# A change to a kernel

A Trainium2 kernel in raw Bass. Each change is traced through the code before it is run; then its result is given, and at the end why.

## The inputs

From the reference program:

~~~python
kernel_name = 'mk_seq_preln_d1_jaxref_r4_a006e2'
~~~

The reference program's inputs, by name, type and shape:

~~~text
L0_attn_x: float32 [2, 2048, 256]
L0_attn_wq: float32 [256, 256]
L0_attn_bq: float32 [256]
L0_attn_wk: float32 [256, 256]
L0_attn_bk: float32 [256]
L0_attn_wv: float32 [256, 256]
L0_attn_bv: float32 [256]
L0_attn_wo: float32 [256, 256]
L0_attn_bo: float32 [256]
L0_attn_w3d: float32 [3, 256]
L0_attn_b3d: float32 [3]
L0_ffn_gate_w: float32 [8, 256]
L0_ffn_gate_bias: float32 [8]
L0_ffn_w1: float32 [8, 256, 256]
L0_ffn_w3: float32 [8, 256, 256]
L0_ffn_w2: float32 [8, 256, 256]
L0_ffn_sw1: float32 [512, 256]
L0_ffn_sw3: float32 [512, 256]
L0_ffn_sw2: float32 [256, 512]
~~~

## The kernel

This version passes the check below. Parts that the changes do not touch are left out, as marked.

~~~python
import concourse.bass as bass
from concourse import mybir
from contextlib import ExitStack
P = 128
NB, S, D = 2, 2048, 256
NT = NB * S // P
TB = S // P
GT = 4
GB = TB // GT
KC = D // P
MW = D + 4
# ... lines 12 to 19 stand in the diff
NS = 512
MC = NS // P
NSLOT = NT * TOPK + NX - 1
N_CHOSEN = 21
RW = D + 6
# ... lines 25 to 32 left out
i32 = mybir.dt.int32
# ... lines 34 to 36 left out
AX = mybir.AxisListType
# ... lines 38 to 41 left out
def attention_and_experts(nc, x, wv, bv, woT, bo, w3dT, b3d, gateT, gate_bias, wT, sw13T, sw2T, out):
    x_v = x.rearrange("b (t p) d -> p (b t) d", p=P)
    out_v = out.rearrange("b (t p) d -> p (b t) d", p=P)
    xs = nc.dram_tensor("slots_in", (NSLOT * P, RW), f32, kind="Internal").ap()
    ys = nc.dram_tensor("token_out", ((TOPK * NT + NSLOT) * P, D), f32, kind="Internal").ap()
# ... lines 47 to 49 left out
    X = outer.enter_context(nc.sbuf_tensor("X", [P, NT, RW], f32))
    st1 = outer.enter_context(nc.sbuf_tensor("st1", [P, NT, 6], f32))
    with ExitStack() as ctx:
        def sb(name, shape, dt=f32):
            return ctx.enter_context(nc.sbuf_tensor(name, shape, dt))
        def sem(name):
            return ctx.enter_context(nc.semaphore(name))
        w3_raw = sb("w3_raw", [P, KC, MW - D])
        mean_of = sb("mean_of", [P, P])
        wst = sb("wst", [P, KC, 6])
        wmv = sb("wmv", [P, KC, 2])
        M_hi = sb("M_hi", [P, KC, MW], f32r)
        M_lo = sb("M_lo", [P, KC, MW], f32r)
        bv_col = sb("bv_col", [P, KC])
        bv_all = sb("bv_all", [P, KC, P])
# ... lines 65 to 71 stand in the diff
        no_row = sb("no_row", [P, NSLOT])
        one_zero = sb("one_zero", [P, TB, 2])
        st = sb("st", [P, TB, 6])
        mv = sb("mv", [P, TB, 2])
        std = sb("std", [P, TB])
        rstd = sb("rstd", [P, TB])
# ... lines 78 to 94 stand in the diff
        QT = sb("QT", [P, S], f32r)
        KTh = sb("KTh", [P, S], f32r)
        KTl = sb("KTl", [P, S], f32r)
        E = sb("E", [P, TRI])
        rden = sb("rden", [P, GT])
        with ExitStack() as first:
            def early(name, shape):
# ... lines 102 to 115 stand in the diff
        s_zero = sem("s_zero")
        s_wv = sem("s_wv")
        s_wo = sem("s_wo")
        s_w3 = sem("s_w3")
        s_bcol = sem("s_bcol")
        s_b3 = sem("s_b3")
        s_bo = sem("s_bo")
# ... lines 123 to 126 left out
        s_w3c = sem("s_w3c")
        s_Mps = sem("s_Mps")
        s_const = sem("s_const")
        s_cps = sem("s_cps")
        s_bv = sem("s_bv")
        s_shift = sem("s_shift")
# ... lines 133 to 135 left out
        s_st = sem("s_st")
# ... lines 137 to 139 left out
        s_T = sem("s_T")
        s_xth = sem("s_xth")
        s_xtl = sem("s_xtl")
        s_vps = [sem(f"s_vps{i}") for i in range(2)]
        s_voh = sem("s_voh")
        s_pos = sem("s_pos")
# ... lines 146 to 154 stand in the diff
        s_dist = sem("s_dist")
        s_exp = sem("s_exp")
        s_eh = sem("s_eh")
        s_eh_act = sem("s_eh_act")
# ... lines 159 to 164 left out
        def off(kt):
            return sum(S - P * k for k in range(kt))
        def block_of(Q, kt):
            q0 = max(P * kt, GT * P * Q)
            w = GT * P * (Q + 1) - q0
            at = off(kt) + q0 - P * kt
            return E[:, at:at + w], q0, w
        blocks = [(Q, kt) for Q in range(GB) for kt in range(GT * Q + GT)]
        NBLK = len(blocks)
        halves = [range(0, GB // 2), range(GB // 2, GB)]
        sq_blocks = [(Q, kt) for half in halves for kt in range(GT * half[-1] + GT)
                     for Q in range(max(kt // GT, half[0]), half[-1] + 1)]
        N_HI_POOL = blocks.index((halves[1][0], 0))
# ... lines 178 to 183 stand in the diff
        @block.sync
        def _(sp):
            for b in range(NB):
                for g in range(GB):
                    n = b * GB + g
                    if b > 0:
                        sp.wait_ge(s_x[g], 16 * b)
                    sp.dma_start(X[:, n * GT:(n + 1) * GT, 0:D], x_v[:, n * GT:(n + 1) * GT, :]).then_inc(s_x[g], 16)
            sp.wait_ge(s_const, 11)
            for i in range(0, NSLOT, 9):
                w = min(9, NSLOT - i)
                sp.dma_start(xs_p[:, i:i + w, :], blank[:, :].unsqueeze(1).to_broadcast([P, w, RW]))\
                  .then_inc(s_zero, 16)
            sp.wait_ge(s_zero, 128)
            sp.dma_start(xs_p[:, :, HOME:HOME + 1], no_row[:, :].unsqueeze(2), allow_slow_non_contiguous=True)\
              .then_inc(s_zero, 16)
            sp.wait_ge(s_zero, 144)
# ... lines 201 to 207 stand in the diff
            pool.memset(one_zero[:, :, 0], 1.0).then_inc(s_const, 1)
            pool.memset(one_zero[:, :, 1], 0.0).then_inc(s_const, 1)
            pool.memset(blank[:, :], 0.0).then_inc(s_const, 1)
            pool.iota(no_row[:, :], pattern=[[P, NSLOT]], base=TOPK * NT * P, channel_multiplier=1,
                      allow_small_or_imprecise_dtypes=True).then_inc(s_const, 1)
            pool.wait_ge(s_const, 9)
            pool.memset(blank[:, FIRST:FIRST + 1], -1.0).then_inc(s_const, 1)
            pool.affine_select(out=ident[:, :], in_=ident[:, :], compare_op=ALU.not_equal, fill=1.0, base=0,
                               pattern=[[-1, P]], channel_multiplier=1).then_inc(s_const, 1)
# ... lines 217 to 224 stand in the diff
                            .then_inc(s_xc, 1)
                def diagonal(kt):
                    blk = E[:, off(kt):off(kt) + P]
                    pool.wait_ge(s_e2, b * NBLK + sq_blocks.index((kt // GT, kt)) + 1 + NQ)
                    pool.affine_select(out=blk, in_=blk, compare_op=ALU.is_ge, fill=1.0e30, base=0,
                                       pattern=[[1, P]], channel_multiplier=-1).then_inc(s_diag, 1)
                    pool.wait_ge(s_diag, 2 * (b * TB + kt) + 1)
                    pool.affine_select(out=blk, in_=blk, compare_op=ALU.not_equal, fill=0.0, base=0,
                                       pattern=[[1, P]], channel_multiplier=-1).then_inc(s_diag, 1)
                def high_part(n):
                    blk, _, w = block_of(*blocks[n])
                    pool.wait_ge(s_exp, b * NBLK + n + 1)
# ... lines 237 to 248 stand in the diff
                    diagonal(kt)
                for n in range(NE, N_HI_POOL):
                    high_part(n)
        @block.scalar
        def _(act):
            act.dma_start(wv_raw[:, :, :], wv.rearrange("(c p) n -> p c n", c=KC)).then_inc(s_wv, 16)
            act.dma_start(woT_raw[:, :, :], woT.rearrange("(c p) n -> p c n", c=KC)).then_inc(s_wo, 16)
            act.dma_start(w3_raw[:, :, 0:3], w3dT.rearrange("(c p) n -> p c n", c=KC)).then_inc(s_w3, 16)
            act.dma_start(bv_col[:, :], bv.rearrange("(c p) -> p c", c=KC), allow_slow_non_contiguous=True)\
               .then_inc(s_bcol, 16)
            act.dma_start(b3_all[:, :], b3d.rearrange("(a n) -> a n", a=1).to_broadcast([P, 3])).then_inc(s_b3, 16)
            act.dma_start(bo_all[:, :], bo.rearrange("(a n) -> a n", a=1).to_broadcast([P, D])).then_inc(s_bo, 16)
            act.wait_ge(s_const, 11)
            for b in range(NB):
                def deviation(g0, n):
                    tiles = slice(g0 * GT, (g0 + n) * GT)
                    act.wait_ge(s_mv, TB * b + (g0 + n) * GT)
                    act.activation(std[:, tiles], mv[:, tiles, 1], ACT.Sqrt, bias=eps_col[:, 0:1]).then_inc(s_std, n)
                def group_hi(g):
# ... lines 268 to 279 stand in the diff
                    if g + 1 < GB:
                        group_hi(g + 1)
                        if b == 0:
                            deviation(g + 1, 1)
                    act.wait_ge(s_rstd, b * GB + g + 1)
                    for j in range(GT):
                        t = g * GT + j
# ... lines 287 to 303 stand in the diff
                    act.wait_ge(s_eb, b * NBLK + n + 1)
                    act.activation(E_hi[:, n % NE, 0:w], blk, ACT.Copy).then_inc(s_eh_act, 1)
                rows = n = 0
# ... lines 307 to 312 stand in the diff
                    rows += GT * half[-1] + GT
                    act.wait_ge(s_dist, b * NROW + rows)
                    for Q in half:
                        for kt in range(GT * Q + GT):
                            blk = block_of(Q, kt)[0]
                            act.activation(blk, blk, ACT.Exp, scale=-SCALE).then_inc(s_exp, 1)
# ... lines 319 to 324 left out
        def _(dve):
            dve.sem_inc(s_xtl, 2 * KC)
            dve.sem_inc(s_vol, GT)
            dve.sem_inc(s_e2, NQ)
            dve.sem_inc(s_x1, 2 * GT)
            def statistics(b, t):
                if t < TB:
                    if t % GT == 0:
                        dve.wait_ge(s_x[t // GT], 16 * b + 16)
                    dve.bn_stats(st[:, t, :], tile_of(X, b * TB + t)).then_inc(s_st, 1)
                if t >= 1:
                    dve.wait_ge(s_st, b * TB + t)
                    dve.bn_aggr(mv[:, t - 1, :], st[:, t - 1, :]).then_inc(s_mv, 1)
            def first_statistics(g):
                for t in range(g * GT, g * GT + GT):
                    if t == g * GT:
                        dve.wait_ge(s_x[g], 16)
                    dve.bn_stats(st[:, t, :], tile_of(X, t)).then_inc(s_st, 1)
                for t in range(g * GT, g * GT + GT):
                    dve.wait_ge(s_st, t + 1)
                    dve.bn_aggr(mv[:, t, :], st[:, t, :]).then_inc(s_mv, 1)
            def over_std(b, g0, n):
                tiles = slice(g0 * GT, (g0 + n) * GT)
                dve.wait_ge(s_std, b * GB + g0 + n)
                dve.reciprocal(rstd[:, tiles], std[:, tiles]).then_inc(s_rstd, n)
            def group_lo(b, g):
                for c in range(KC):
                    dve.wait_ge(s_xth, KC * (b * GB + g) + c + 1)
                    dve.tensor_tensor(XT_lo[:, g % 2, c, :], T_ps[g % 2][c][:, :],
                                      XT_hi[:, g % 2, c, :].bitcast(f32), ALU.subtract).then_inc(s_xtl, 1)
            dve.wait_ge(s_const, 11)
# ... lines 356 to 362 left out
            for c in range(KC):
                dve.wait_ge(s_wmv, c + 1)
                dve.tensor_scalar(wv_raw[:, c, :], wv_raw[:, c, :], wmv[:, c, 0:1], None, ALU.subtract)\
                   .then_inc(s_wc, 1)
            first_statistics(0)
# ... lines 368 to 376 stand in the diff
            first_statistics(1)
            for c in range(KC):
                dve.wait_ge(s_chi, c + 1)
# ... lines 380 to 385 stand in the diff
                        first_statistics(g + 1)
                    if g + 1 < GB:
                        group_lo(b, g + 1)
                        if b == 0:
                            over_std(0, g + 1, 1)
                    if b == 0 and g == 0:
                        dve.wait_ge(s_b3, 16)
                    dve.wait_ge(s_rstd, b * GB + g + 1)
                    for j in range(GT):
                        t = g * GT + j
                        dve.wait_ge(s_voh, b * TB + t + 1)
                        dve.scalar_tensor_tensor(out=pos[:, t, :], in0=V_ps[j][:, D:D + 3], scalar=rstd[:, t:t + 1],
                                                 in1=b3_all[:, :], op0=ALU.mult, op1=ALU.add).then_inc(s_pos, 1)
# ... lines 399 to 465 stand in the diff
                    dve.tensor_scalar(blk, Q_ps[n % NQ][:, 0:w], 0.0, None, ALU.max).then_inc(s_e2, 1)
                def finish(Q, j):
                    t = b * TB + GT * Q + j
                    n = GT * Q + j
                    if j < GT - 1:
                        dve.wait_ge(s_acc, b * (GT - 1) * GB + (GT - 1) * Q + j + 1)
                    else:
                        dve.wait_ge(s_eb, b * NBLK + blocks.index((Q, GT * Q + j)) + 1 + NE)
                    dve.reciprocal(rden[:, j:j + 1], O_ps[Q % 2][j][:, D:D + 1]).then_inc(s_rd, 1)
                    dve.wait_ge(s_rd, b * TB + n + 1)
                    dve.wait_ge(s_xc, t + 1)
                    dve.scalar_tensor_tensor(out=tile_of(X, t), in0=O_ps[Q % 2][j][:, 0:D], scalar=rden[:, j:j + 1],
                                             in1=tile_of(X, t), op0=ALU.mult, op1=ALU.add).then_inc(s_x1, 1)
                    dve.wait_ge(s_x1, t + 1 + 2 * GT)
                    dve.bn_stats(st1[:, t, :], tile_of(X, t))
                def split_lo(n):
                    blk, _, w = block_of(*blocks[n])
# ... lines 483 to 486 left out
                    dve.tensor_tensor(E_lo[:, n % NE, 0:w], blk, E_hi[:, n % NE, 0:w].bitcast(f32),
                                      ALU.subtract).then_inc(s_el, 1)
                for n, (Q, kt) in enumerate(blocks):
                    split_lo(n)
                    if b + 1 < NB and 0 <= n - N_STAT <= TB:
                        statistics(b + 1, n - N_STAT)
                    if Q > 0 and kt < GT - 1:
                        finish(Q - 1, kt)
                        if kt == GT - 2:
                            finish(Q - 1, kt + 1)
                for j in range(GT):
                    finish(GB - 1, j)
                    if b + 1 < NB and j == 1:
                        group_lo(b + 1, 0)
                if b + 1 < NB:
                    over_std(b + 1, 0, GB)
        @block.tensor
        def _(pe):
            pe.sem_inc(s_eb, NE)
            pe.wait_ge(s_const, 11)
            def group_transpose(b, g):
                G = b * GB + g
                pe.wait_ge(s_x[g], 16 * b + 16)
                for c in range(KC):
                    pe.wait_ge(s_xtl, KC * G + c + 1)
                    for j in range(GT):
                        mm = pe.transpose(T_ps[g % 2][c][:, j * P:(j + 1) * P],
                                          X[:, G * GT + j, c * P:(c + 1) * P], ident[:, :])
                    mm.then_inc(s_T, 1)
            def values(b, g, tiles):
                G = b * GB + g
# ... lines 518 to 523 stand in the diff
                        hi, lo = XT_hi[:, g % 2, c, tok], XT_lo[:, g % 2, c, tok]
                        pe.matmul(out, hi, M_hi[:, c, :], start=(c == 0), stop=False)
                        pe.matmul(out, hi, M_lo[:, c, :], start=False, stop=False)
                        mm = pe.matmul(out, lo, M_hi[:, c, :], start=False, stop=(c == KC - 1))
                    mm.then_inc(s_vps[j % 2], 1)
# ... lines 529 to 531 left out
            for ci in range(KC):
                for cd in range(KC):
                    mm = pe.matmul(M_ps[ci][:, 0:D], wv_raw[:, cd, ci * P:(ci + 1) * P], woT_raw[:, cd, :],
                                   start=(cd == 0), stop=(cd == KC - 1))
# ... lines 536 to 549 stand in the diff
                        values(b, 0, range(2))
                        pe.wait_ge(s_x1, b * TB + 2 * GT)
                        group_transpose(b, 1)
                        values(b, 0, range(2, GT))
                    else:
# ... lines 555 to 591 stand in the diff
                        group_transpose(b + 1, 0)
                    pe.wait_ge(s_el, b * NBLK + n + 1)
                    q0 = max(kt, GT * Q)
                    for qt in range(q0, GT * Q + GT):
                        j = qt - GT * Q
                        if kt == 0:
                            pe.wait_ge(s_x1, b * TB + GT * Q + j + 1)
                        cols = slice((qt - q0) * P, (qt - q0 + 1) * P)
                        pe.matmul(O_ps[Q % 2][j][:, 0:D + 2], E_hi[:, n % NE, cols], VO[:, kt, 0:D + 2],
                                  start=(kt == 0), stop=False)
                        pe.matmul(O_ps[Q % 2][j][:, 0:D], E_hi[:, n % NE, cols], VO[:, kt, D + 2:VW],
                                  start=False, stop=False)
                        mm = pe.matmul(O_ps[Q % 2][j][:, 0:D + 2], E_lo[:, n % NE, cols], VO[:, kt, 0:D + 2],
                                       start=False, stop=(kt == qt))
                        if kt == qt and j < GT - 1:
                            mm.then_inc(s_acc, 1)
                    mm.then_inc(s_eb, 1)
    with ExitStack() as ctx:
        def sb(name, shape, dt=f32):
            return ctx.enter_context(nc.sbuf_tensor(name, shape, dt))
        def sem(name):
            return ctx.enter_context(nc.semaphore(name))
        ident = sb("ident2", [P, P])
# ... lines 615 to 644 left out
        before = sb("before", [P, P], bf16)
        ones_b = sb("ones_b", [P, P], bf16)
        one8 = sb("one8", [P, NX])
        n_i = sb("n_i", [P, NX], i32)
        n_j = sb("n_j", [P, NX], i32)
# ... lines 650 to 654 left out
        expert = sb("expert", [P, NSLOT], i32)
        def whole_and_low(name, shape):
            with nc.sbuf_tensor(name + "_raw", shape, f32) as raw:
# ... lines 658 to 663 left out
        with nc.sbuf_tensor("W_hi", [P, KC, NX, 3 * D], f32r) as W_hi:
            with nc.sbuf_tensor("W_raw", [P, KC, NX, 3 * D], f32) as W_raw:
                pass
            with nc.sbuf_tensor("W_lo", [P, KC, NX, 3 * D], f32r) as W_lo:
# ... lines 668 to 670 left out
        with ExitStack() as first:
            def early(name, shape, dt=f32):
                return first.enter_context(nc.sbuf_tensor(name, shape, dt))
            XN = early("XN2", [P, 2, GT, D])
            sg = early("sg", [P, 2, GT * P])
            lgT = sg
            h_hi = early("h_hi", [P, 2, GT * P], f32r)
            with nc.sbuf_tensor("hf", [P, 2, GT * P], f32) as hf:
                pass
            h_lo = early("h_lo", [P, 2, GT * P], f32r)
            XT_hi = early("XT2_hi", [P, 2, KC, GT * P], f32r)
            XT_lo = early("XT2_lo", [P, 2, KC, GT * P], f32r)
        XS = sb("XS", [P, 4, RW])
        XSN = sb("XSN", [P, 2, D])
# ... lines 685 to 692 left out
        bank = [ctx.enter_context(nc.psum_tensor(f"bank{i}", [P, 512], f32)) for i in range(8)]
        TL_ps, L_ps, LT_ps, C_ps = (bank[0:2], bank[2:4]), bank[4:6], bank[6:8], bank[6:8]
        gs_ps = bank[7][:, 256:256 + NX]
        T_ps, G_ps, U_ps, Z_ps = bank[0:2], bank[2:4], bank[4:6], bank[6:8]
        XT_ps, S_ps, HT_ps, Y_ps = bank[0:2], bank[2:4], bank[4:6], bank[6:8]
        s_const = sem("f_const")
# ... lines 699 to 708 left out
        s_T = sem("f_T")
# ... lines 710 to 766 left out
        def _(sp):
# ... lines 768 to 775 left out
            sp.wait_ge(s_T, N_T + KC * HALF)
# ... lines 777 to 790 left out
            for g in range(NG):
                for t in range(g * GT, g * GT + GT):
                    sp.wait_ge(s_y, t + 1)
                    sp.dma_start(out_v[:, t, :], X[:, t, 0:D]).then_inc(s_out, 16)
            sp.wait_ge(s_out, 16 * NT)
        @block.gpsimd
        def _(pool):
            def const(ins):
                ins.then_inc(s_const, 1)
# ... lines 800 to 813 left out
            pool.wait_ge(s_const, 11)
# ... lines 815 to 824 left out
            def scatter(t, k):
                pool.indirect_dma_start(out=xs,
                                        out_offset=bass.IndirectOffsetOnAxis(ap=slot[k][:, t:t + 1], axis=0),
                                        in_=X[:, t, :], in_offset=None).then_inc(s_sc[t // GT], 16)
# ... lines 829 to 839 left out
            def meta_of(i):
# ... lines 841 to 843 left out
                pool.tensor_tensor(home[:, i:i + 1], back[:, i:i + 1], row[:, HOME:HOME + 1], ALU.add).then_inc(s_meta, 1)
# ... lines 845 to 867 left out
        def _(act):
            act.sem_inc(s_ys, 2)
            act.wait_ge(s_const, 13)
            act.wait_ge(s_gate, 32)
            act.activation(gate_hi[:, :, :], gate_raw[:, :, :], ACT.Copy).then_inc(s_whi, 1)
            def logits_hi(G, v):
                for c in range(KC):
                    act.wait_ge(s_T, G * KC + c + 1)
                    act.activation(XT_hi[:, v, c, :], TL_ps[v][c][:, :], ACT.Copy).then_inc(s_xth, 1)
            def logits_copy(G, v):
                act.wait_ge(s_lps, G + 1)
                act.activation(lgT[0:NX, v, :], L_ps[v][0:NX, :], ACT.Copy).then_inc(s_lc, 1)
# ... lines 880 to 882 left out
            act.activation(std[:, :], mv[:, :, 1], ACT.Sqrt, bias=eps_col[:, 0:1]).then_inc(s_std, 1)
# ... lines 884 to 889 left out
            def group_hi(G):
                for c in range(KC):
                    act.wait_ge(s_T, N_T + KC * G + c + 1)
                    act.activation(XT_hi[:, place(G), c, :], T_ps[c][:, :], ACT.Copy).then_inc(s_xth, 1)
# ... lines 894 to 898 left out
            def chunk_hi(n):
# ... lines 900 to 902 left out
                act.activation(h_hi[:, n % 2, :], hf[:, n % 2, :], ACT.Copy).then_inc(s_hh, 1)
            def shared(groups):
                for G in groups:
                    for n in range(MC * G, MC * G + MC):
# ... lines 907 to 910 left out
                        if n < KC * NX:
                            act.activation(W_hi[:, n % KC, n // KC, :], W_raw[:, n % KC, n // KC, :],
                                           ACT.Copy).then_inc(s_wrh, 1)
# ... lines 914 to 950 left out
        def _(dve):
# ... lines 952 to 956 left out
            dve.wait_ge(s_const, 13)
# ... lines 958 to 962 left out
            def logits_lo(G, v):
                for c in range(KC):
                    dve.wait_ge(s_xth, G * KC + c + 1)
                    dve.tensor_tensor(XT_lo[:, v, c, :], TL_ps[v][c][:, :], XT_hi[:, v, c, :].bitcast(f32),
                                      ALU.subtract).then_inc(s_xtl, 1)
# ... lines 968 to 982 left out
            dve.tensor_copy(X[:, :, MEAN], mv[:, :, 0]).then_inc(s_cols, 1)
            dve.tensor_copy(X[:, :, RSTD], rstd[:, :]).then_inc(s_cols, 1)
# ... lines 985 to 990 left out
            def group_lo(G):
                for c in range(KC):
                    dve.wait_ge(s_xth, KC * (NG + G) + c + 1)
                    dve.tensor_tensor(XT_lo[:, place(G), c, :], T_ps[c][:, :], XT_hi[:, place(G), c, :].bitcast(f32),
                                      ALU.subtract).then_inc(s_xtl, 1)
# ... lines 996 to 999 left out
            step = [0]
            def done(ins):
                step[0] += 1
                ins.then_inc(s_r, 1)
                dve.wait_ge(s_r, step[0])
# ... lines 1005 to 1152 left out
        def _(pe):
# ... lines 1154 to 1158 left out
            def logits_transpose(G, v):
                for c in range(KC):
                    pe.wait_ge(s_xtl, G * KC + c + 1)
                    for j in range(GT):
                        mm = pe.transpose(TL_ps[v][c][:, j * P:(j + 1) * P], X[:, G * GT + j, c * P:(c + 1) * P],
                                          ident[:, :])
                    mm.then_inc(s_T, 1)
            def logits(G, v):
# ... lines 1167 to 1170 left out
                for c in range(KC):
                    mm = three(L_ps[v][0:NX, :], gate_hi[:, c, :], gate_lo[:, c, :], XT_hi[:, v, c, :],
                               XT_lo[:, v, c, :], c == 0, c == KC - 1)
                mm.then_inc(s_lps, 1)
            def turn_logits(v):
                for j in range(GT):
                    mm = pe.transpose(LT_ps[v][:, j * NX:(j + 1) * NX], lgT[0:NX, v, j * P:(j + 1) * P],
# ... lines 1178 to 1182 left out
            for c in range(KC):
                mm = pe.matmul(gs_ps, ones_f[:, :], gate_raw[:, c, :], start=(c == 0), stop=(c == KC - 1))
# ... lines 1185 to 1196 left out
            def group_transpose(G):
                pe.wait_ge(s_xn, N_XN + GT * G + GT)
                for c in range(KC):
                    pe.wait_ge(s_xtl, N_XTL + KC * (G - 1) + c + 1)
                    for j in range(GT):
                        mm = pe.transpose(T_ps[c][:, j * P:(j + 1) * P], XN[:, place(G), j, c * P:(c + 1) * P],
                                          ident[:, :])
                    mm.then_inc(s_T, 1)
            def products(n):
# ... lines 1206 to 1209 left out
                for w, bk, s_ready in ((0, G_ps, s_g), (NS, U_ps, s_u)):
                    rows = slice(w + m * P, w + (m + 1) * P)
                    for c in range(KC):
                        mm = three(bk[n % 2][:, :], sw13_hi[:, c, rows], sw13_lo[:, c, rows],
                                   XT_hi[:, place(G), c, :], XT_lo[:, place(G), c, :], c == 0, c == KC - 1)
                    mm.then_inc(s_ready, 1)
            def outputs(n):
                G, m = n // MC, n % MC
                pe.wait_ge(s_hl, n + 1)
                for j in range(GT):
# ... lines 1220 to 1222 left out
                    mm = three(Z_ps[j // 2][:, (j % 2) * D:(j % 2 + 1) * D], h_hi[:, n % 2, tok],
# ... lines 1224 to 1256 left out
            def transpose_tokens(i, v, slot4, k4):
                pe.wait_ge(s_sn, i + 1)
                pe.wait_ge(s_xsl, i + 1)
                for c in range(KC):
                    mm = pe.transpose(XT_ps[v][:, c * P:(c + 1) * P], XSN[:, i % 2, c * P:(c + 1) * P], ident[:, :])
                mm.then_inc(s_xsT, 1)
            def gate_up(i, v, q):
# ... lines 1264 to 1266 left out
                for c in range(KC):
                    mm = three(S_ps[v][:, :], XST_hi[:, v, c, :], XST_lo[:, v, c, :], w[c][0], w[c][1],
                               c == 0, c == KC - 1)
                mm.then_inc(s_s1, 1)
            def transpose_hidden(i, v):
                pe.wait_ge(s_hr, i + 3)
                pe.wait_ge(s_hTl, i + 1)
                for c in range(KC):
                    mm = pe.transpose(HT_ps[v][:, c * P:(c + 1) * P], hr[:, v, c * P:(c + 1) * P], ident[:, :])
                mm.then_inc(s_hT, 1)
            def down(i, v, q):
# ... lines 1278 to 1280 left out
                for c in range(KC):
                    mm = three(Y_ps[v][:, 0:D], hT_hi[:, v, c, :], hT_lo[:, v, c, :], w[c][0], w[c][1],
# ... lines 1283 to 1322 left out
~~~

## The check

Each version is built for the chip and then run in the instruction-level simulator with its race detector on. The run must end, and the outputs must be finite and agree with the reference within bounds. A version can fail by a data race, a semaphore race, a deadlock, NaN or inf, wrong values, a read of memory that it has not written, or a refusal by the build. The simulator fills memory that was never written with NaN and refuses most reads of bytes that still belong to an earlier tile.

## Change 1, to the kernel above

~~~diff
--- before.py
+++ after.py
@@ -12,8 +12,11 @@
 VW = 2 * D + 2
 TRI = sum(S - P * k for k in range(TB))
 KR = 32
+NR = 2 * KR
+ONE_Q, ONE_K = 27, 29
 NQ = 4
-N_FQ, N_FKH, N_POS = 30, 34, 45
+N_H, N_LH, N_LL, N_FQ, N_POS = 2, 4, 7, 14, 15
+N_ACT = 11
 NE = 8
 NG = NT // GT
 NX, TOPK = 8, 2
@@ -65,7 +68,10 @@
         bo_all = sb("bo_all", [P, D])
         b3_all = sb("b3_all", [P, 3])
         shift = sb("shift", [P, D])
-        one_f = sb("one_f", [1, P])
+        w3_sq = sb("w3_sq", [P, KC, 3])
+        reach = sb("reach", [P, 3])
+        most = sb("most", [P, 2])
+        part = sb("part", [P, 2])
         ident = sb("ident", [P, P])
         eps_col = sb("eps_col", [P, 1])
         blank = sb("blank", [P, RW])
@@ -78,17 +84,15 @@
         VO = sb("VO", [P, TB, VW], f32r)
         pos = sb("pos", [P, TB, 3])
         pmax = sb("pmax", [P, 1])
-        pmax_row = sb("pmax_row", [1, 1])
         pbits = sb("pbits", [P, 1], i32)
         magic = sb("magic", [P, 1])
         hsum = sb("hsum", [P, TB, 3])
-        h = sb("h", [P, TB, 3])
         l = sb("l", [P, TB, 3])
-        lh = sb("lh", [P, TB, 3], f32r)
+        terms = sb("terms", [P, TB, 9])
         t3 = sb("t3", [P, TB, 3])
         t3b = sb("t3b", [P, TB, 3])
-        nrm = sb("nrm", [P, 2, TB])
-        nrm_hi = sb("nrm_hi", [P, 2, TB], f32r)
+        nrm = sb("nrm", [P, TB, 2])
+        nrm2 = sb("nrm2", [P, TB, 2, 2])
         with ExitStack() as first:
             XT_hi = first.enter_context(nc.sbuf_tensor("XT_hi", [P, 2, KC, GT * P], f32r))
             XT_lo = first.enter_context(nc.sbuf_tensor("XT_lo", [P, 2, KC, GT * P], f32r))
@@ -102,14 +106,15 @@
                 return first.enter_context(nc.sbuf_tensor(name, shape, f32))
             wv_raw = early("wv_raw", [P, KC, D])
             woT_raw = early("woT_raw", [P, KC, D])
-            FQ = early("FQ", [P, TB, P])
-            FKh = early("FKh", [P, TB, P])
-            FKl = early("FKl", [P, TB, P])
+            FQ = early("FQ", [P, TB, 2, KR])
+            FK = early("FK", [P, TB, 2, KR])
         E_hi = sb("E_hi", [P, NE, 512], f32r)
         E_lo = sb("E_lo", [P, NE, 512], f32r)
         bank = [ctx.enter_context(nc.psum_tensor(f"a_bank{i}", [P, 512], f32)) for i in range(8)]
         T_ps, V_ps = (bank[0:2], bank[6:8]), bank[2:6]
-        M_ps, c_ps, w3_ps, turn_ps, spread_ps = bank[2:4], bank[4], bank[5], bank[0], bank[1]
+        M_ps = bank[2:4]
+        c_ps, w3_ps, reach_ps = bank[4][:, 0:D], bank[5][:, 0:3], bank[5][:, 4:7]
+        F_ps = bank[4:8]
         O_ps = (bank[0:4], bank[4:8])
         Q_ps = bank[0:4]
         s_x = [sem(f"s_x_group{g}") for g in range(GB)]
@@ -146,9 +151,16 @@
         s_vol = sem("s_vol")
         s_fz = sem("s_fz")
         s_f = sem("s_f")
-        s_pt = sem("s_pt")
+        s_c = sem("s_c")
+        s_w3q = sem("s_w3q")
+        s_rps = sem("s_rps")
+        s_reach = sem("s_reach")
+        s_part = sem("s_part")
+        s_magic = sem("s_magic")
+        s_fka = sem("s_fka")
         s_ft = sem("s_ft")
         s_fr = sem("s_fr")
+        s_frd = sem("s_frd")
         s_q = sem("s_q")
         s_e2 = sem("s_e2")
         s_diag = sem("s_diag")
@@ -178,6 +190,13 @@
         AHEAD = 3
         N_STAT = NBLK - 6 - TB
         NROW = sum(GT * half[-1] + GT for half in halves)
+        TURNS = [("Q", 0), ("K", 0), ("Q", 1), ("K", 1), ("Q", 2), ("Q", 3), ("K", 2), ("K", 3)]
+        N_FIRST = 3
+        LOW_BY_DVE = 1
+        def copied_by_act(n):
+            return sum((2 if kind == "K" else 1) - (m == LOW_BY_DVE) for m, (kind, _) in enumerate(TURNS[:n]))
+        def columns(g):
+            return slice(g * GT * P, (g + 1) * GT * P)
         def row_of(half, kt):
             q0, q1 = max(P * kt, GT * P * half[0]), GT * P * (half[-1] + 1)
             return E[:, off(kt) + q0 - P * kt:off(kt) + q1 - P * kt]
@@ -201,7 +220,7 @@
         @block.gpsimd
         def _(pool):
             pool.memset(ident[:, :], 0.0).then_inc(s_const, 1)
-            pool.memset(one_f[:, :], 1.0).then_inc(s_const, 1)
+            pool.memset(part[:, :], 0.0).then_inc(s_const, 1)
             pool.memset(eps_col[:, :], EPS).then_inc(s_const, 1)
             pool.memset(mean_of[:, :], 1.0 / D).then_inc(s_const, 1)
             pool.memset(w3_raw[:, :, 3:MW - D], 0.0).then_inc(s_const, 1)
@@ -217,8 +236,15 @@
             for b in range(NB):
                 if b > 0:
                     pool.wait_ge(s_eb, b * NBLK + NE)
-                for F in (FQ, FKh, FKl):
-                    pool.memset(F[:, :, :], 0.0).then_inc(s_fz, 1)
+                for F, at in ((FQ, ONE_Q), (FK, ONE_K)):
+                    pool.memset(F[:, :, :, :], 0.0).then_inc(s_fz, 1)
+                    pool.wait_ge(s_fz, 4 * b + (2 if F is FQ else 4) - 1)
+                    pool.memset(F[:, :, :, at:at + 2], 1.0).then_inc(s_fz, 1)
+                if b == 0:
+                    pool.wait_ge(s_fz, 4)
+                    pool.memset(part[0:KR, 0:1], 1.0).then_inc(s_part, 1)
+                    pool.memset(part[KR:NR, 1:2], 1.0).then_inc(s_part, 1)
+                    pool.wait_ge(s_part, 2)
                 def add_shift(tiles):
                     for t in tiles:
                         pool.tensor_tensor(tile_of(X, b * TB + t), tile_of(X, b * TB + t), shift[:, :], ALU.add)\
@@ -237,12 +263,17 @@
                     pool.wait_ge(s_eb, b * NBLK + n + 1)
                     pool.tensor_copy(E_hi[:, n % NE, 0:w], blk).then_inc(s_eh, 1)
                 half = GT * len(halves[0])
-                pool.wait_ge(s_f, N_POS * (b + 1))
-                pool.wait_ge(s_shift, 1)
-                add_shift(range(TB - GT))
+                if b == 0:
+                    pool.wait_ge(s_c, 1)
+                    pool.wait_ge(s_bo, 16)
+                    pool.tensor_tensor(shift[:, :], shift[:, :], bo_all[:, :], ALU.add).then_inc(s_shift, 1)
+                    pool.wait_ge(s_shift, 1)
+                pool.wait_ge(s_st, TB * (b + 1))
+                for g in range(GB):
+                    pool.wait_ge(s_T, KC * ((b * GB + g) + 1))
+                    add_shift(range(g * GT, g * GT + GT))
                 for kt in range(half):
                     diagonal(kt)
-                add_shift(range(TB - GT, TB))
                 for n in range(NE):
                     high_part(n)
                 for kt in range(half, TB):
@@ -268,12 +299,21 @@
                     for c in range(KC):
                         act.wait_ge(s_T, KC * (b * GB + g) + c + 1)
                         act.activation(XT_hi[:, g % 2, c, :], T_ps[g % 2][c][:, :], ACT.Copy).then_inc(s_xth, 1)
+                if b == 0:
+                    act.wait_ge(s_bcol, 16)
+                    for c in range(KC):
+                        act.activation(bv_all[:, c, :], bv_col[:, c:c + 1].to_broadcast([P, P]), ACT.Copy)\
+                           .then_inc(s_bv, 1)
                 group_hi(0)
                 if b == 0:
                     deviation(0, 1)
                     for c in range(KC):
                         act.wait_ge(s_Mps, c + 1)
                         act.activation(M_hi[:, c, 0:D], M_ps[c][:, 0:D], ACT.Copy).then_inc(s_chi, 1)
+                    act.wait_ge(s_cps, 1)
+                    act.activation(shift[:, :], c_ps, ACT.Copy).then_inc(s_c, 1)
+                    act.wait_ge(s_rps, 1)
+                    act.activation(reach[:, :], reach_ps, ACT.Sqrt, scale=float(D * D)).then_inc(s_reach, 1)
                 else:
                     deviation(0, GB)
                 for g in range(GB):
@@ -287,17 +327,33 @@
                         act.wait_ge(s_vps[j % 2], 2 * (b * GB + g) + j // 2 + 1)
                         act.activation(VO[:, t, 0:D], V_ps[j][:, 0:D], ACT.Copy, scale=rstd[:, t:t + 1])\
                            .then_inc(s_voh, 1)
-                if b == 0:
-                    act.wait_ge(s_bcol, 16)
-                    for c in range(KC):
-                        act.activation(bv_all[:, c, :], bv_col[:, c:c + 1].to_broadcast([P, P]), ACT.Copy)\
-                           .then_inc(s_bv, 1)
-                for k, dst in enumerate((QT, KTh, KTl)):
-                    for g in range(GB):
-                        n = GB * k + g
-                        act.wait_ge(s_ft, 3 * GB * b + n + 1)
-                        act.activation(dst[:, g * 512:(g + 1) * 512], Q_ps[n % 4][:, :], ACT.Copy)\
-                           .then_inc(s_fr, 1)
+                def key_terms(at, n, src):
+                    act.activation(FK[:, :, 1, at:at + 3 * n].rearrange("p t (a c) -> p t a c", a=n),
+                                   terms[:, :, src:src + 3].unsqueeze(2).to_broadcast([P, TB, n, 3]),
+                                   ACT.Copy, scale=-2.0).then_inc(s_fka, 1)
+                act.wait_ge(s_fz, 4 * (b + 1))
+                act.wait_ge(s_f, N_POS * b + N_H)
+                act.activation(FK[:, :, 0, 0:3], terms[:, :, 0:3], ACT.Copy, scale=-2.0).then_inc(s_fka, 1)
+                act.activation(FQ[:, :, 0, 0:3], terms[:, :, 0:3], ACT.Copy).then_inc(s_fka, 1)
+                key_terms(3, 2, 0)
+                act.wait_ge(s_f, N_POS * b + N_LH)
+                key_terms(9, 3, 3)
+                act.wait_ge(s_f, N_POS * b + N_LL)
+                key_terms(18, 3, 6)
+                act.wait_ge(s_part, 2)
+                def turn_out(n):
+                    kind, g = TURNS[n]
+                    act.wait_ge(s_ft, len(TURNS) * b + n + 1)
+                    if kind == "Q":
+                        act.activation(QT[0:NR, columns(g)], F_ps[n % 4][0:NR, :], ACT.Copy).then_inc(s_fr, 1)
+                    else:
+                        act.activation(KTh[0:NR, columns(g)], F_ps[n % 4][0:NR, :], ACT.Copy,
+                                       scale=part[0:NR, 0:1]).then_inc(s_fr, 1)
+                        if n != LOW_BY_DVE:
+                            act.activation(KTl[0:NR, columns(g)], F_ps[n % 4][0:NR, :], ACT.Copy,
+                                           scale=part[0:NR, 1:2]).then_inc(s_fr, 1)
+                for n in range(N_FIRST):
+                    turn_out(n)
                 def high_part(n):
                     blk, _, w = block_of(*blocks[n])
                     act.wait_ge(s_exp, b * NBLK + n + 1)
@@ -307,6 +363,8 @@
                 for half in halves:
                     for kt in range(GT * half[-1] + GT):
                         row = row_of(half, kt)
+                        if rows == 0 and N_FIRST + kt < len(TURNS):
+                            turn_out(N_FIRST + kt)
                         act.wait_ge(s_e2, b * NBLK + sq_blocks.index((half[-1], kt)) + 1 + NQ)
                         act.wait_ge(s_diag, 2 * (b * TB + kt) + 2)
                         act.activation(row, row, ACT.Sqrt).then_inc(s_dist, 1)
@@ -368,9 +426,10 @@
             group_lo(0, 0)
             dve.wait_ge(s_w3m, 1)
             dve.tensor_tensor(w3_raw[:, :, 0:3], w3_raw[:, :, 0:3],
-                              w3_ps[:, 0:3].unsqueeze(1).to_broadcast([P, KC, 3]), ALU.subtract).then_inc(s_w3c, 1)
+                              w3_ps.unsqueeze(1).to_broadcast([P, KC, 3]), ALU.subtract).then_inc(s_w3c, 1)
             dve.wait_ge(s_w3c, 1)
             dve.tensor_copy(M_hi[:, :, D:MW], w3_raw[:, :, :]).then_inc(s_w3c, 1)
+            dve.tensor_tensor(w3_sq[:, :, :], w3_raw[:, :, 0:3], w3_raw[:, :, 0:3], ALU.mult).then_inc(s_w3q, 1)
             dve.wait_ge(s_w3c, 2)
             dve.tensor_tensor(M_lo[:, :, D:MW], w3_raw[:, :, :], M_hi[:, :, D:MW].bitcast(f32), ALU.subtract)\
                .then_inc(s_M, 1)
@@ -380,6 +439,20 @@
                 dve.tensor_tensor(M_lo[:, c, 0:D], M_ps[c][:, 0:D], M_hi[:, c, 0:D].bitcast(f32), ALU.subtract)\
                    .then_inc(s_M, 1)
             over_std(0, 0, 1)
+            def scale_of_positions():
+                dve.wait_ge(s_reach, 1)
+                dve.wait_ge(s_b3, 16)
+                dve.tensor_reduce(most[:, 0:1], reach[:, :], AX.X, ALU.max).then_inc(s_magic, 1)
+                dve.tensor_reduce(most[:, 1:2], b3_all[:, :], AX.X, ALU.max, apply_absolute_value=True)\
+                   .then_inc(s_magic, 1)
+                dve.wait_ge(s_magic, 2)
+                dve.tensor_tensor(pmax[:, :], most[:, 0:1], most[:, 1:2], ALU.add).then_inc(s_magic, 1)
+                dve.wait_ge(s_magic, 3)
+                dve.tensor_scalar(pbits[:, :], pmax[:, :].bitcast(i32), 0x7F800000, None, ALU.bitwise_and)\
+                   .then_inc(s_magic, 1)
+                dve.wait_ge(s_magic, 4)
+                dve.tensor_scalar(magic[:, :], pbits[:, :].bitcast(f32), 1.5 * 2.0 ** 14, None, ALU.mult)\
+                   .then_inc(s_magic, 1)
             for b in range(NB):
                 for g in range(GB):
                     if b == 0 and 1 < g + 1 < GB:
@@ -399,67 +472,56 @@
                         dve.scalar_tensor_tensor(out=VO[:, t, D + 2:VW], in0=V_ps[j][:, 0:D], scalar=rstd[:, t:t + 1],
                                                  in1=VO[:, t, 0:D].bitcast(f32), op0=ALU.mult,
                                                  op1=ALU.subtract).then_inc(s_vol, 1)
+                    if b == 0 and g == 1:
+                        scale_of_positions()
                 step = [0]
                 def put(ins):
                     step[0] += 1
                     ins.then_inc(s_f, 1)
-                def done(ins):
-                    put(ins)
-                    dve.wait_ge(s_f, N_POS * b + step[0])
+                def after(n):
+                    dve.wait_ge(s_f, N_POS * b + n)
                 dve.wait_ge(s_pos, TB * b + TB)
-                put(dve.tensor_reduce(pmax[:, :], pos[:, :, :].rearrange("p t c -> p (t c)"), AX.X, ALU.max,
-                                      apply_absolute_value=True))
-                dve.wait_ge(s_pt, 2 * b + 1)
-                put(dve.tensor_reduce(pmax_row[:, :], turn_ps[0:1, 0:P], AX.X, ALU.max))
-                dve.wait_ge(s_pt, 2 * b + 2)
-                done(dve.tensor_copy(pmax[:, :], spread_ps[:, 0:1]))
-                done(dve.tensor_scalar(pbits[:, :], pmax[:, :].bitcast(i32), 0x7F800000, None, ALU.bitwise_and))
-                done(dve.tensor_scalar(magic[:, :], pbits[:, :].bitcast(f32), 1.5 * 2.0 ** 14, None, ALU.mult))
-                done(dve.tensor_scalar(hsum[:, :, :], pos[:, :, :], magic[:, 0:1], None, ALU.add))
-                done(dve.tensor_scalar(h[:, :, :], hsum[:, :, :], magic[:, 0:1], None, ALU.subtract))
-                done(dve.tensor_tensor(l[:, :, :], pos[:, :, :], h[:, :, :], ALU.subtract))
-                put(dve.tensor_copy(lh[:, :, :], l[:, :, :]))
-                put(dve.tensor_tensor(t3[:, :, :], h[:, :, :], h[:, :, :], ALU.mult))
-                done(dve.scalar_tensor_tensor(out=t3b[:, :, :], in0=h[:, :, :], scalar=2.0, in1=l[:, :, :],
-                                              op0=ALU.mult, op1=ALU.add))
-                put(dve.tensor_reduce(nrm[:, 0, :], t3[:, :, :], AX.X, ALU.add))
-                done(dve.tensor_tensor(t3b[:, :, :], t3b[:, :, :], l[:, :, :], ALU.mult))
-                done(dve.tensor_reduce(nrm[:, 1, :], t3b[:, :, :], AX.X, ALU.add))
-                done(dve.tensor_copy(nrm_hi[:, :, :], nrm[:, :, :]))
-                dve.wait_ge(s_fz, 3 * (b + 1))
-                lhf = lh[:, :, :].bitcast(f32)
-                ll = FQ[:, :, KR + 3:KR + 6]
-                put(dve.tensor_tensor(ll, l[:, :, :], lhf, ALU.subtract))
-                n_ll = step[0]
-                def norms(k, F, at):
-                    put(dve.tensor_copy(F[:, :, at], nrm_hi[:, k, :].bitcast(f32)))
-                    put(dve.tensor_tensor(F[:, :, at + 1], nrm[:, k, :], nrm_hi[:, k, :].bitcast(f32), ALU.subtract))
-                put(dve.tensor_copy(FQ[:, :, 0:3], h[:, :, :]))
-                put(dve.memset(FQ[:, :, 3:5], 1.0))
-                put(dve.memset(FQ[:, :, KR + 24:KR + 26], 1.0))
-                norms(0, FQ, 5)
-                norms(1, FQ, KR + 26)
-                for k, src in ((0, lhf), (6, h[:, :, :]), (9, h[:, :, :]), (12, lhf), (15, lhf)):
-                    put(dve.tensor_copy(FQ[:, :, KR + k:KR + k + 3], src))
-                dve.wait_ge(s_f, N_POS * b + n_ll)
-                for k in (18, 21):
-                    put(dve.tensor_copy(FQ[:, :, KR + k:KR + k + 3], ll))
+                dve.wait_ge(s_magic, 5)
+                dve.wait_ge(s_fka, 5 * b)
+                put(dve.tensor_scalar(hsum[:, :, :], pos[:, :, :], magic[:, 0:1], None, ALU.add))
+                after(1)
+                h, lh, ll = (terms[:, :, k:k + 3] for k in (0, 3, 6))
+                put(dve.tensor_scalar(h, hsum[:, :, :], magic[:, 0:1], None, ALU.subtract))
+                assert step[0] == N_H
+                after(2)
+                put(dve.tensor_tensor(l[:, :, :], pos[:, :, :], h, ALU.subtract))
+                after(3)
+                put(dve.tensor_copy(lh.bitcast(f32r), l[:, :, :]))
+                assert step[0] == N_LH
+                put(dve.tensor_tensor(t3[:, :, :], h, h, ALU.mult))
+                put(dve.scalar_tensor_tensor(out=t3b[:, :, :], in0=h, scalar=2.0, in1=l[:, :, :],
+                                             op0=ALU.mult, op1=ALU.add))
+                after(4)
+                put(dve.tensor_tensor(ll, l[:, :, :], lh, ALU.subtract))
+                assert step[0] == N_LL
+                after(5)
+                put(dve.tensor_reduce(nrm[:, :, 0], t3[:, :, :], AX.X, ALU.add))
+                after(6)
+                put(dve.tensor_tensor(t3b[:, :, :], t3b[:, :, :], l[:, :, :], ALU.mult))
+                after(9)
+                put(dve.tensor_reduce(nrm[:, :, 1], t3b[:, :, :], AX.X, ALU.add))
+                dve.wait_ge(s_fz, 4 * (b + 1))
+                after(7)
+                put(dve.tensor_copy(FQ[:, :, 1, 0:27].rearrange("p t (a c) -> p t a c", a=3),
+                                    terms[:, :, :].unsqueeze(2).to_broadcast([P, TB, 3, 9])))
+                after(10)
+                put(dve.tensor_copy(nrm2[:, :, :, 0].bitcast(f32r), nrm[:, :, :]))
+                after(12)
+                put(dve.tensor_tensor(nrm2[:, :, :, 1], nrm[:, :, :], nrm2[:, :, :, 0], ALU.subtract))
+                after(13)
+                put(dve.tensor_copy(FQ[:, :, :, ONE_K:ONE_K + 2], nrm2[:, :, :, :]))
                 assert step[0] == N_FQ
-                put(dve.memset(FKh[:, :, 5:7], 1.0))
-                norms(0, FKh, 3)
-                put(dve.tensor_scalar(FKh[:, :, 0:3], h[:, :, :], -2.0, None, ALU.mult))
-                assert step[0] == N_FKH
-                put(dve.memset(FKl[:, :, KR + 26:KR + 28], 1.0))
-                norms(1, FKl, KR + 24)
-                for k, src in ((0, h[:, :, :]), (3, h[:, :, :]), (6, lhf), (12, lhf), (18, lhf)):
-                    put(dve.tensor_scalar(FKl[:, :, KR + k:KR + k + 3], src, -2.0, None, ALU.mult))
-                for k in (9, 15, 21):
-                    put(dve.tensor_scalar(FKl[:, :, KR + k:KR + k + 3], ll, -2.0, None, ALU.mult))
+                put(dve.tensor_copy(FK[:, :, :, ONE_Q:ONE_Q + 2], nrm2[:, :, :, :]))
                 assert step[0] == N_POS
-                if b == 0:
-                    dve.wait_ge(s_cps, 1)
-                    dve.wait_ge(s_bo, 16)
-                    dve.tensor_tensor(shift[:, :], c_ps[:, 0:D], bo_all[:, :], ALU.add).then_inc(s_shift, 1)
+                dve.wait_ge(s_part, 2)
+                dve.wait_ge(s_ft, len(TURNS) * b + LOW_BY_DVE + 1)
+                dve.tensor_scalar(KTl[0:NR, columns(TURNS[LOW_BY_DVE][1])], F_ps[LOW_BY_DVE % 4][0:NR, :],
+                                  part[0:NR, 1:2], None, ALU.mult).then_inc(s_frd, 1)
                 for n, (Q, kt) in enumerate(sq_blocks):
                     blk, _, w = block_of(Q, kt)
                     dve.wait_ge(s_q, b * NBLK + n + 1)
@@ -518,6 +580,10 @@
                 pe.wait_ge(s_xtl, KC * G + 3 * KC)
                 for j in tiles:
                     pe.wait_ge(s_vol, GT * G + j + 1)
+                    if G == 0 and j == 2:
+                        pe.wait_ge(s_c, 1)
+                    if G == 0 and j == 3:
+                        pe.wait_ge(s_reach, 1)
                     tok = slice(j * P, (j + 1) * P)
                     out = V_ps[j][:, 0:MW]
                     for c in range(KC):
@@ -536,14 +602,23 @@
                 mm.then_inc(s_Mps, 1)
             pe.wait_ge(s_w3, 16)
             for c in range(KC):
-                mm = pe.matmul(w3_ps[:, 0:3], mean_of[:, :], w3_raw[:, c, 0:3], start=(c == 0), stop=(c == KC - 1))
+                mm = pe.matmul(w3_ps, mean_of[:, :], w3_raw[:, c, 0:3], start=(c == 0), stop=(c == KC - 1))
             mm.then_inc(s_w3m, 1)
+            pe.wait_ge(s_bv, KC)
+            for cd in range(KC):
+                mm = pe.matmul(c_ps, bv_all[:, cd, :], woT_raw[:, cd, :], start=(cd == 0), stop=(cd == KC - 1))
+            mm.then_inc(s_cps, 1)
             for b in range(NB):
                 for g in range(GB):
                     if b == 0:
                         if g + 1 < GB:
                             group_transpose(0, g + 1)
                         if g == 0:
+                            pe.wait_ge(s_w3q, 1)
+                            for c in range(KC):
+                                mm = pe.matmul(reach_ps, mean_of[:, :], w3_sq[:, c, :],
+                                               start=(c == 0), stop=(c == KC - 1))
+                            mm.then_inc(s_rps, 1)
                             pe.wait_ge(s_M, 4)
                         values(0, g, range(GT))
                     elif g == 0:
@@ -555,37 +630,36 @@
                         if g + 1 < GB:
                             group_transpose(b, g + 1)
                         values(b, g, range(GT))
-                pe.wait_ge(s_f, N_POS * b + 1)
                 pe.wait_ge(s_vol, GT * GB * b + GT * GB + GT)
-                pe.transpose(turn_ps[0:1, 0:P], pmax[:, :], ident[:, :]).then_inc(s_pt, 1)
-                pe.wait_ge(s_f, N_POS * b + 2)
-                pe.matmul(spread_ps[:, 0:1], one_f[:, :], pmax_row[:, :], start=True, stop=True).then_inc(s_pt, 1)
-                if b == 0:
-                    pe.wait_ge(s_bv, KC)
-                    for cd in range(KC):
-                        mm = pe.matmul(c_ps[:, 0:D], bv_all[:, cd, :], woT_raw[:, cd, :],
-                                       start=(cd == 0), stop=(cd == KC - 1))
-                    mm.then_inc(s_cps, 1)
-                for k, (F, ready) in enumerate(((FQ, N_FQ), (FKh, N_FKH), (FKl, N_POS))):
-                    pe.wait_ge(s_f, N_POS * b + ready)
-                    for g in range(GB):
-                        n = GB * k + g
-                        if n >= 4:
-                            pe.wait_ge(s_fr, 3 * GB * b + n - 3)
-                        for j in range(GT):
-                            mm = pe.transpose(Q_ps[n % 4][:, j * P:(j + 1) * P], F[:, g * GT + j, :],
-                                              ident[:, :])
-                        mm.then_inc(s_ft, 1)
-                pe.wait_ge(s_fr, 3 * GB * b + 3 * GB)
+                def copied(n):
+                    pe.wait_ge(s_fr, N_ACT * b + copied_by_act(n))
+                    pe.wait_ge(s_frd, b + (n > LOW_BY_DVE))
+                def turn(n):
+                    kind, g = TURNS[n]
+                    pe.wait_ge(s_f, N_POS * b + (N_FQ if kind == "Q" else N_POS))
+                    pe.wait_ge(s_fka, 5 * b + 5)
+                    if n >= 4:
+                        copied(n - 3)
+                    F = FQ if kind == "Q" else FK
+                    for j in range(GT):
+                        mm = pe.transpose(F_ps[n % 4][0:NR, j * P:(j + 1) * P],
+                                          F[:, g * GT + j, :, :].rearrange("p a n -> p (a n)"), ident[:, :])
+                    mm.then_inc(s_ft, 1)
+                for n in range(N_FIRST):
+                    turn(n)
+                first = len(halves[0])
+                need = {(0, 0): 2, (1, 0): 3, (1, GT): 4, (2, 0): 6, (2, 2 * GT): 7, (3, 3 * GT): 8}
                 for n, (Q, kt) in enumerate(sq_blocks):
+                    if (Q, kt) in need:
+                        copied(need[Q, kt])
                     _, q0, w = block_of(Q, kt)
                     pe.wait_ge(s_e2, b * NBLK + n + 1)
                     key = slice(kt * P, (kt + 1) * P)
-                    pe.matmul(Q_ps[n % NQ][:, 0:w], KTh[:, key], QT[:, q0:q0 + w], start=True, stop=False)
-                    pe.matmul(Q_ps[n % NQ][:, 0:w], KTl[:, key], QT[:, q0:q0 + w], start=False, stop=True)\
+                    pe.matmul(Q_ps[n % NQ][:, 0:w], KTh[0:NR, key], QT[0:NR, q0:q0 + w], start=True, stop=False)
+                    pe.matmul(Q_ps[n % NQ][:, 0:w], KTl[0:NR, key], QT[0:NR, q0:q0 + w], start=False, stop=True)\
                       .then_inc(s_q, 1)
-                if b == 0:
-                    pe.wait_ge(s_shift, 1)
+                    if Q == first - 1 and N_FIRST + kt < len(TURNS):
+                        turn(N_FIRST + kt)
                 for n, (Q, kt) in enumerate(blocks):
                     if b + 1 < NB and n == NBLK - 1:
                         pe.wait_ge(s_x1, b * TB + 2 * GT + GT * (GB - 1))
~~~

### Trace

1. Diff by hunk.
   - Constants: `NR`=64, `ONE_Q`/`ONE_K`, `N_*` counts, `N_ACT`=11.
   - Buffers: `w3_sq`, `reach`, `most`, `part`, `terms`, `nrm2` come in. `one_f`, `pmax_row`, `h`, `lh`, `nrm_hi` go. FQ and FK become `[P, TB, 2, KR]`.
   - PSUM: `c_ps` in bank 4, `w3_ps` and `reach_ps` in bank 5, `F_ps` in banks 4-7.
   - Semaphores: `s_c`, `s_w3q`, `s_rps`, `s_reach`, `s_part`, `s_magic`, `s_fka`, `s_frd` in, `s_pt` out.
   - Pool: ones columns, `part`, `shift`, earlier `add_shift`.
   - ACT: `bv_all` first, `shift`, `reach`, key terms, `turn_out`.
   - DVE: `scale_of_positions`, 15 position steps, one low copy.
   - PE: early `c_ps`, `reach_ps`, turns mixed with the square blocks.

2. Space. `one_f` (512 B), `h`, `lh` and `nrm_hi` leave, while `terms` (576), `nrm2` (256) and small items arrive. The overlaid FQ and FK fall from 24 KiB to 8 KiB. The phase does not grow.

3. Early PSUM. `c_ps` is written after `s_bv` >= 2, and ACT fills `bv_all` before `group_hi(0)`, so nothing circular arises. Could `values(0, 0)` overwrite bank 4 or 5 too soon? V_ps[2] is bank 4 and waits `s_c`; V_ps[3] is bank 5 and waits `s_reach`. The `reach_ps` matmul waits `s_w3q`, whose instruction follows `dve.wait_ge(s_w3c, 1)`, so the DVE read of `w3_ps` is complete. The start flag clears bank 5 bits, but `w3_ps` has no further use.

4. Start-up deadlock. ACT waits for `s_rps`; PE reaches it after `group_transpose(0, 1)`, which needs `s_xtl` 3 and 4, covered by the initial 4. DVE gives `s_w3q` after `group_lo(0, 0)`, which needs only `group_hi(0)`. No cycle. `scale_of_positions` comes at g=1, after `s_reach` was needed by g=0 anyway.

5. Scale. `mean_of` gives ||w||²/D on every partition; times D² under the root gives sqrt(D)·||w||, a bound on the normalized row's product, and max|b3| is added. `magic` is 1.5·2^(e+14), so h is a multiple of 2^(e-9) below about 2^(e+1): 11 bits. A looser bound only moves bits from h to l, and the lh and ll terms cover l. The `s_magic` waits 2, 3, 4, 5 separate every dependent pair.

6. Position steps by count: hsum 1, h 2, l 3, lh 4, t3 5, t3b 6, ll 7, nrm0 8, product 9, nrm1 10, FQ low 11, hi 12, lo 13, FQ norm 14, FK norm 15. The asserts agree. Each reader has its `after`: 7 after 4, 8 after 5, 9 after 6, 10 after 9, 11 after 7, 12 after 10 (which includes 8), 13 after 12, 14 after 13. In batch 1 `s_fka` >= 5 protects `terms` from ACT reads of batch 0.

7. Columns. FQ part 0 holds h, ones at 27:29, norm at 29:31. FK part 0 holds -2h, norm at 27:29, ones at 29:31. Part 1 of FQ is [h lh ll] three times in 0:27. FK part 1 has zeros in 0:3, -2h in 3:9, -2lh in 9:18, -2ll in 18:27. All nine products occur once, with h·h only in part 0. Column 31 and the gaps come from the memset.
   ACT and DVE write these buffers unordered with each other, but their columns are disjoint.

8. Pool. `s_fz` runs 4b+1 to 4b+4, with waits at 4b+1 and 4b+3 before the ones. `part` is zeroed among the constants and its ones wait `s_fz` 4; users wait `s_part` 2. Batch 1 memsets follow `s_eb` >= NBLK+8, so E_hi data in those bytes is dead. `shift` waits `s_c`, `s_bo`, then `s_shift`. `add_shift` on group g waits all 16 statistics and `s_T` 2(4b+g+1), so both raw readers of X are done.

9. Turns. `copied_by_act` over eight turns is 4·1+4·2-1 = 11. Turn 4 waits `s_fr` 1; turn 5 reuses bank 5 and waits `s_fr` 2 and `s_frd` b+1; turn 7 waits 5. Square blocks: (0,0) needs 2 turns, (1,0) Q1 gives 3, (1,4) K1 gives 4, (2,0) and (3,0) Q2, Q3 give 6, (2,8) gives 7, (3,12) gives 8. Each but (3,0), which comes after (2,0), appears in `need`.

10. Interleaving. PE issues turn 3 after (1,0), turn 7 after (1,4). ACT takes turn 3+kt before row kt. Block n=4 waits `s_e2` 5, that is one DVE rectification, reachable once `s_ft` 2 released DVE. Turn 7 needs ACT turn 3, already taken at kt=0. No cycle, batch 1 alike.

11. Overlays. XT_hi and XT_lo are 8 KiB each, under QT and KTh. Turn copies follow `s_ft`, and PE completes the value matmuls earlier in its order. FQ and FK lie under E_hi; exponentials start after all turns of the first half, so E_hi writes follow the last transpose. Banks 4-7 for O at Q=1 come later through `s_el`.

12. Bank 5 at turn 1. ACT runs `KTh[0:NR, columns(g)], F_ps[n % 4][0:NR, :]` after `s_ft` 2, and DVE runs the KTl `tensor_scalar` from `F_ps[LOW_BY_DVE % 4]` after the same value. Does anything order these two reads? No: DVE does not wait `s_fr`, ACT does not wait `s_frd`. The Trainium skill's PSUM page says ScalarE and VectorE reads of one bank and quadrant at once raise a collision on the chip, reads against reads included. The bytes are only read, so no value order is broken; a detector that counts read pairs per bank would report this one, and the printed lines do not settle whether it does.

13. Operands. 64-row transposes and K=64 matmuls start at partition 0; the `part` slice starts at 32 with 32 rows; the DVE copy has one PSUM input and one [P, 1] scalar. Broadcast copies have three free dims. KTh and KTl together split rows by `part`, and zeros meet only finite values.

14. Weighing. Counts, overlays, columns and waits close. The riskiest new access is the paired read of bank 5 at turn 1, for which no line orders the readers; later overwriting is closed by `copied(2)` in turn 5. As both sides only read, a pass is the likelier forecast, with a bank conflict as the main alternative.

Verdict before the run: it passes the check (chance of passing: 62 in 100).

### Result

The version failed with a data race.

~~~text
PsumBankConflict: PSUM bank conflict (core 0): Activation READ(a_bank5) and the earlier DVE READ(a_bank5) both use PSUM bank 5, partitions 0-31, and nothing orders them: the earlier instruction is DVE instruction #110 and engine Activation is only synchronized with DVE instructions through #109.
Prior Instruction I-1208 : DVE TensorScalarPtr wait:S[s_ft]>=2 out=[dt.float32r@KTl_set:[[2048, 64], [1, 512]]] in=[dt.float32@a_bank5_set:[[512, 64], [1, 512]], dt.float32@part_set+1:[[2, 64], [1, 1]]] op0=AluOpType.mult reverse0=False op1=AluOpType.bypass reverse1=False apply_transpose=False is_tensor_scalar_addr=False is_scalar_tensor_tensor=False is_tensor_tensor_scan=False negate_second_output=False  update:S[s_frd]++1
Current Instruction I-512 : ACT Activation wait:S[s_ft]>=2 out=[dt.float32r@KTh_set:[[2048, 64], [1, 512]]] in=[dt.float32@a_bank5_set:[[512, 64], [1, 512]], 0, dt.float32@part_set:[[2, 64], [1, 1]], 0] func=ActivationFunctionType.Copy  update:S[s_fr]++1
~~~

## Trying a fix

Step 12 found this fault: the two reads of a_bank5 are its ACT copy into KTh (I-512) and DVE `tensor_scalar` into KTl (I-1208, `s_frd`). Both wait only for `s_ft` >= 2. The missing piece is a DVE wait for `s_fr`, at the count `copied_by_act(LOW_BY_DVE + 1)`, which is 2.

~~~diff
--- before.py
+++ after.py
@@ -521,4 +521,5 @@
                 dve.wait_ge(s_part, 2)
                 dve.wait_ge(s_ft, len(TURNS) * b + LOW_BY_DVE + 1)
+                dve.wait_ge(s_fr, N_ACT * b + copied_by_act(LOW_BY_DVE + 1))
                 dve.tensor_scalar(KTl[0:NR, columns(TURNS[LOW_BY_DVE][1])], F_ps[LOW_BY_DVE % 4][0:NR, :],
                                   part[0:NR, 1:2], None, ALU.mult).then_inc(s_frd, 1)
~~~

ACT raises `s_fr` to 11b + 2 when its turn 1 copy completes, so the DVE read of bank 5 now follows it, and turn 5 already waits for both readers. ACT needs nothing from DVE between step 7 of the positions and turn 1 beyond what DVE has already issued, so no cycle arises. Space is unchanged. The remaining risk is a second fault, in the early use of banks 4 and 5 or in the overlays, which this conflict may have hidden. Chance of passing: 84 in 100.

The patched version passed the check.

The passing run confirms that one DVE wait on `s_fr`, at `N_ACT * b + 2`, orders the two readers of bank 5 in both batches; the patched version was not run on a chip. The patch cures the fault and keeps the split of the copies. It gives up the overlap of the ACT and DVE reads at turn 1. A wait by ACT on `s_frd` before its turn 1 copy would order them too.

## Why change 1 failed

The deciding rule is that two engines may not use one PSUM bank and quadrant unordered, reads included. The Trainium skill's PSUM page and the message agree on it. In the kernel before the change only ACT read the turned blocks, so its own queue kept the readers of a bank apart.

A chip would be harmed when the reads overlap: the page measures ScalarE-read against VectorE-read as raising `PSUM_COLLISION` (status 1004) with mostly wrong reader data. This kernel was not run on a chip.

The trace in hindsight. Step 12 found the exact pair and rightly saw that no line orders it. It left open whether the detector counts two reads, and only the result shows that it does. But the skill rule it cited covers reads against reads, so the unordered pair was already a fault on the chip and ground to forecast a failure.

Step 14 drew the wrong conclusion: "As both sides only read, a pass is the likelier forecast". It treated the case as one of byte values, though step 12 had already stated that the hazard is by bank and quadrant. The claim that "no value order is broken" also misses that colliding readers mostly get wrong data on the chip.

The recounts in steps 6 and 9 hold: 15 position steps, 11 ACT copies, and the `s_fr` and `s_frd` waits before turn 5. Those waits guard the later overwrite only, not the two readers. No second fault showed in the run of the patched version.

To carry over. When a change lets two engines access one PSUM bank and quadrant, look for a wait, or a chain of waits, that orders the two accesses, or keep the engines on different banks or quadrants. A shared producer semaphore orders neither against the other, and both being reads does not excuse it.
